# A change to a kernel

A Trainium2 kernel in raw Bass. Each change is traced through the code before it is run; then its result is given, and at the end why.

## The inputs

From the reference program:

~~~python
kernel_name = 'mk_macaron_d1_jaxref_r8_5e2197'
~~~

The reference program's inputs, by name, type and shape:

~~~text
L0_attn_x: float32 [2, 512, 256]
L0_attn_wq: float32 [2048, 256]
L0_attn_wk: float32 [512, 256]
L0_attn_wv: float32 [512, 256]
L0_attn_wo: float32 [256, 2048]
L0_ffn_gate_w: float32 [32, 256]
L0_ffn_Wg: float32 [32, 256, 96]
L0_ffn_Wu: float32 [32, 256, 96]
L0_ffn_Wd: float32 [32, 96, 256]
L0_ffn_cWg: float32 [16, 256, 128]
L0_ffn_cWu: float32 [16, 256, 128]
L0_ffn_cWd: float32 [16, 128, 256]
~~~

## The kernel

This version passes the check below. Parts that the changes do not touch are left out, as marked.

~~~python
import numpy as np
import concourse.bass as bass
from concourse import mybir
from contextlib import ExitStack
P = 128
B, S, D = 2, 512, 256
T = B * S
TT = T // P
SB = S // P
KD = D // P
H, HKV, DH = 16, 4, 128
GROUPS = H // HKV
E, TOP_K, MI = 32, 4, 96
NCH, CI = 16, 128
# ... lines 15 to 25 stand in the diff
DEPTH = 2
BEHIND = 7
# ... lines 28 to 34 stand in the diff
    ACT = mybir.ActivationFunctionType
    AX = mybir.AxisListType
    ctx = ExitStack()
    with ctx:
        def sb(name, shape, dt=f32):
            return ctx.enter_context(nc.sbuf_tensor(name, shape, dt))
        def sem(name):
            return ctx.enter_context(nc.semaphore(name))
        def sems(name, n):
            return [sem(f"{name}{i}") for i in range(n)]
        xn_dram = [nc.dram_tensor(f"xn_dram{l}", (T, D), f32).ap() for l in range(2)]
        z_dram = [nc.dram_tensor(f"z_dram{l}", (T * TOP_K + SLOT_TILES * P, D), f32).ap() for l in range(2)]
        w_ch_sb = sb("w_ch_sb", [P, NCH * CH_COLS])
        w_down_sb = sb("w_down_sb", [MI, E * D])
        gate_sb = sb("gate_sb", [P, KD, E])
        x_sb = sb("x_sb", [P, TT, D])
        xn_sb = sb("xn_sb", [P, TT, D])
# ... lines 52 to 67 stand in the diff
        rvar = sb("rvar", [P, TT])
        rstd = sb("rstd", [P, TT])
# ... lines 70 to 72 left out
        ixf = sb("ixf", [P, TT, TOP_K])
        member2 = sb("member2", [P, 2, TT, E], f16)
        member = sb("member", [P, TT, E], f16)
        top_rel = sb("top_rel", [P, TT, TOP_K])
# ... lines 77 to 87 stand in the diff
        slot_qi = sb("slot_qi", [P, TT * TOP_K], i32)
# ... lines 89 to 98 stand in the diff
        dest_empty = sb("dest_empty", [P, QW])
        dest = sb("dest", [P, QW], i32)
        rot = sb("rot", [P, 2, S])
        cos_sb, sin_sb = rot[:, 0, :], rot[:, 1, :]
        wkv_sb = sb("wkv_sb", [P, 2, KD, DH])
        wk_sb, wv_sb = wkv_sb[:, 0, :, :], wkv_sb[:, 1, :, :]
        wq_all = sb("wq_all", [P, 2, KD, DH])
        wq_sb = [wq_all[:, u, :, :] for u in range(2)]
        wo_all = sb("wo_all", [P, 2, D])
# ... lines 108 to 110 left out
        rope = sb("rope", [P, 4, S])
        rope_a, rope_b = [rope[:, u, :] for u in range(2)], [rope[:, 2 + u, :] for u in range(2)]
        kqT = sb("kqT", [P, 4, S])
# ... lines 114 to 125 left out
        with nc.sbuf_tensor("w_exp_sb", [P, E * EXP_COLS], f32) as w_exp_sb:
# ... lines 127 to 139 left out
        w_whole = {("q", u): wq_all[:, u, :, :].rearrange("p k n -> p (k n)") for u in range(2)}
        w_whole |= {("o", u): wo_sb[u] for u in range(2)}
# ... lines 142 to 150 stand in the diff
        act = [rot[:, 1, u * WI:(u + 1) * WI] for u in range(2)]
        actT = [wkv_sb[:, u, :, :] for u in range(2)]
        y_sb = [probs_all[:, u * D:(u + 1) * D] for u in range(YB)]
        z_rooms = [kqT[:, 0:2, :].rearrange("p a s -> p (a s)"), kqT[:, 2:4, :].rearrange("p a s -> p (a s)"),
# ... lines 155 to 160 stand in the diff
        dest_hot = kqT[:, 0, 0:TOP_K * QW].rearrange("p (k q) -> p k q", q=QW)
# ... lines 162 to 168 stand in the diff
        gate_in, const_in = sem("gate_in"), sem("const_in")
        x_loaded = sems("x_loaded", TT)
        w_in = sems("w_in", NCH)
        dve_step = sem("dve_step")
        rvar_ready, rstd_ready = sem("rvar_ready"), sem("rstd_ready")
        xn_ready, xnT_mm, xnT_copied = sem("xn_ready"), sem("xnT_mm"), sem("xnT_copied")
        xn_stored = sems("xn_stored", 2)
        logits_mm = sem("logits_mm")
        top_ready, index_ready, rel_ready, exp_ready = sem("top_ready"), sem("index_ready"), sem("rel_ready"), sem("exp_ready")
# ... lines 178 to 188 stand in the diff
        results_stored = sem("results_stored")
        xgT_ready = sems("xgT_ready", 2)
        h_mm, silu_ready, act_ready = sems("h_mm", 2), sems("silu_ready", 2), sems("act_ready", 2)
        actT_mm, actT_ready = sems("actT_mm", 2), sems("actT_ready", 2)
        y_mm, y_copied = sems("y_mm", 2), sem("y_copied")
        z_in, z_scaled, x_part = sems("z_in", ZB), sem("z_scaled"), sem("x_part")
        x_done = sem("x_done")
        out_stored = sem("out_stored")
        kv_in, wq_in, wo_in, decay_in = sem("kv_in"), sems("wq_in", 2), sems("wo_in", 2), sems("decay_in", 2)
        kv_copied = sem("kv_copied")
        idle_ready = sem("idle_ready")
        proj_mm, rope_read, roped = sem("proj_mm"), sem("rope_read"), sem("roped")
        scores_mm, masked = sem("scores_mm"), sems("masked", 2)
# ... lines 202 to 208 stand in the diff
        def uses(l, t, s, buffers):
            return (l * SLOT_TILES + t - s + buffers - 1) // buffers
        def skip(eng, l, t, rings):
            for ring in rings:
                for s, signal in enumerate(ring):
                    eng.wait_ge(signal, uses(l, t, s, len(ring)))
# ... lines 215 to 233 stand in the diff
            if n < 0:
                return [("q", 0, 0), ("k", 0, 0), ("v", 0, 0), ("v", 0, 1), ("k", 0, 1), ("t", 0, 0)]
# ... lines 236 to 262 left out
        def load_results(sp, l, between=None):
            sp.wait_ge(results_stored, l + 1)
            for i in range(TT):
                n = l * TT + i
                if between and i == ZB:
                    between()
                if n >= ZB:
# ... lines 270 to 275 stand in the diff
                sp.dma_start(x_sb[:, i, :], x_in[i * P:(i + 1) * P, :]).then_inc(x_loaded[i], 16)
                if i == 1:
                    sp.dma_start(ident_sb[:], ident[:, :]).then_inc(gate_in, 16)
                    sp.dma_start(gate_sb[:], gate[:, :, :]).then_inc(gate_in, 16)
# ... lines 280 to 304 stand in the diff
                sp.dma_start(wk_sb, wk[g, :, :]).then_inc(kv_in, 16)
                sp.dma_start(wv_sb, wv[g, :, :]).then_inc(kv_in, 16)
            def load_head(h):
                u = h % 2
                if h >= 2:
                    sp.wait_ge(proj_mm, order.index(("q", 2 * (h - 2) + 1, 1)) + 1)
                sp.dma_start(wq_sb[u], wq[h, :, :]).then_inc(wq_in[u], 16)
                if h >= 2:
                    sp.wait_ge(pv_mm, B * (h - 1))
                sp.dma_start(decay_sb[u], decay[h, :, :]).then_inc(decay_in[u], 16)
                if h >= 2:
                    sp.wait_ge(wo_mm, 2 * (h - 1))
                sp.dma_start(wo_sb[u], wo[h, :, :]).then_inc(wo_in[u], 16)
            def first_loads():
                load_kv(0)
                load_head(0)
                sp.dma_start(cos_sb, cos[:, :]).then_inc(const_in, 16)
                sp.dma_start(sin_sb, sin[:, :]).then_inc(const_in, 16)
            load_results(sp, 0, first_loads)
            for h in range(1, H):
                load_head(h)
                if h % GROUPS == 1 and h // GROUPS + 1 < HKV:
# ... lines 327 to 333 stand in the diff
                sp.dma_start(out[i * P:(i + 1) * P, :], x_sb[:, i, :]).then_inc(out_stored, 16)
            sp.wait_ge(out_stored, 16 * TT)
        def split_lo(pool, key):
            buffer = split_buffer(key)
            pool.wait_ge(w_split_hi, split_order.index(key) + 1)
            nc.gpsimd.tensor_tensor(w_lo[buffer], w_whole[buffer], w_hi[buffer].bitcast(f32),
                                    ALU.subtract).then_inc(w_split, 1)
        def one_hot_r(eng, n):
            return eng.tensor_scalar(hot_r[:, n, :], iota16_sb[:], slot_r[:, n:n + 1], None, ALU.is_equal)
        def moe_pool(pool, l):
# ... lines 344 to 347 left out
            pool.wait_ge(ids_ready, l + 1)
            def gather(t):
# ... lines 350 to 356 stand in the diff
                if t == 0:
# ... lines 358 to 364 stand in the diff
                    gather(t)
                    if t >= LAG:
                        scatter(t - LAG)
            def drain(t):
                for u in range(t - LAG, t):
                    scatter(u)
                for u in range(YB):
# ... lines 372 to 378 stand in the diff
                if i < TT:
                    pool.wait_ge(z_scaled, n + 1)
                    nc.gpsimd.tensor_tensor(x_sb[:, i, :], x_sb[:, i, :], z_sb[n % ZB][:, TOP_K - 1, :], ALU.add).then_inc(x_part, 1)
# ... lines 382 to 384 left out
                if l == 0 and i >= lag:
                    pool.wait_ge(xnT_copied, TT + i - lag + 1)
                    cols = slice((i - lag) * P, (i - lag + 1) * P)
                    nc.gpsimd.tensor_tensor(xnT_lo[:, :, cols], xnT[:, :, cols], xnT_hi[:, :, cols].bitcast(f32),
                                            ALU.subtract).then_inc(xnT_split, 1)
        @block.gpsimd
        def _(pool):
# ... lines 392 to 458 left out
        def norm_act(act_e, s, beside=None):
            def transposed(i):
# ... lines 461 to 465 left out
                rows = xT_ps[n % 2][:, 0:D].rearrange("p (k t) -> p k t", k=KD)
# ... lines 467 to 490 left out
                transposed(i)
        def moe_act(act_e, l, beside=None):
# ... lines 493 to 499 stand in the diff
                act_e.wait_ge(act_ready[s], n)
                nc.scalar.activation(silu_g[s], h_ps[s][:, 0:WI], ACT.Silu).then_inc(silu_ready[s], 1)
            def results_out(t):
                s, n = slot_of(l, t)
                act_e.wait_ge(y_mm[s], n + 1)
                y, _ = slot_of(l, t, YB)
                if t >= YB:
                    act_e.wait_ge(y_scattered[l][t % YB], t // YB * 16)
                nc.scalar.activation(y_sb[y], y_ps[s][:, 0:D], ACT.Copy).then_inc(y_copied, 1)
            def tiles(a, b):
                for t in range(a, b):
                    silu(t)
                    if t >= 2:
                        results_out(t - 2)
            def drain(t):
                results_out(t - 2)
# ... lines 516 to 522 stand in the diff
            norm_act(act_e, 1)
            copy_projected(act_e, ("v", 0, 0))
# ... lines 525 to 551 left out
        def norm_dve(dve, tick, s, beside=None):
            done = {}
            def after(key):
                if key in done:
                    dve.wait_ge(dve_step, done[key])
            def add(i, k):
# ... lines 558 to 606 left out
        def route_dve(dve, tick, link, l):
            if l == 0:
                dve.wait_ge(const_in, 16 * N_CONST)
            def members(a, b):
# ... lines 611 to 614 left out
                for h in range(2):
                    ins = nc.vector.tensor_tensor(member2[:, h, a:b, :], chosen[:, a:b, 2 * h, :], chosen[:, a:b, 2 * h + 1, :], ALU.add)
# ... lines 617 to 626 left out
            top_index(dve, l, TT - 1)
            members(TT - 2, TT).then_inc(member_ready, 1)
# ... lines 629 to 655 stand in the diff
            hot_q4 = hot_q.rearrange("p (t k) q -> p t k q", k=TOP_K)
            for k in range(TOP_K):
                equal = tick(nc.vector.tensor_tensor(hot_q4[:, :, k, :], iota16_sb[:, 0:QW].unsqueeze(1).broadcast_to([P, TT, QW]),
                                                     slot_q4[:, :, k].unsqueeze(2).broadcast_to([P, TT, QW]), ALU.is_equal))
                for n in pairs[k * TT:(k + 1) * TT]:
                    if n not in pool_hot:
                        one_hot_r(nc.vector, n).then_inc(hot_r_by_dve, 1)
# ... lines 663 to 677 stand in the diff
            link(nc.vector.tensor_reduce(dest_k[:], dest_hot.rearrange("p k q -> p q k"), AX.X, ALU.add))
            link(nc.vector.scalar_tensor_tensor(dest_k[:], ids_sum[:], float(TOP_K), dest_k[:], ALU.mult, ALU.add))
            nc.vector.scalar_tensor_tensor(dest[:], dest_k[:], -float(TOP_K), dest_empty[:], ALU.add, ALU.add).then_inc(dest_ready, 1)
# ... lines 681 to 690 left out
        def experts_dve(dve, l):
            def rows_in(t):
                g, gn = slot_of(l, t, XG)
                s, n = slot_of(l, t)
                dve.wait_ge(xg_used[g], gn + 1)
                dve.wait_ge(h_mm[s], n)
                nc.vector.tensor_copy(xgT[s], xT_ps[s][:, 0:D].rearrange("p (k t) -> p k t", k=KD)).then_inc(xgT_ready[s], 1)
            def hidden_in(t):
                s, n = slot_of(l, t)
                dve.wait_ge(actT_mm[s], n + 1)
                dve.wait_ge(y_mm[s], n)
                nc.vector.tensor_copy(actT[s][0:MI, 0, :], aT_ps[s][0:MI, 0:P])
                nc.vector.tensor_copy(actT[s][:, 1, :], aT_ps[s][:, P:2 * P]).then_inc(actT_ready[s], 1)
            def product(t):
                s, n = slot_of(l, t)
                dve.wait_ge(silu_ready[s], n + 1)
                dve.wait_ge(actT_mm[s], n)
                nc.vector.tensor_tensor(act[s][:, 0:MI], silu_g[s][:, 0:MI], h_ps[s][:, WI:WI + MI], ALU.mult)
                nc.vector.scalar_tensor_tensor(act[s][:, MI:WI], silu_g[s][:, MI:WI], SMALL_SCALE,
                                               h_ps[s][:, WI + MI:2 * WI], ALU.mult, ALU.mult).then_inc(act_ready[s], 1)
            def tiles(a, b):
                for t in range(a, b):
                    rows_in(t)
                    if t >= 2:
                        hidden_in(t - 2)
                    if t >= 1:
                        product(t - 1)
            def drain(t):
                hidden_in(t - 2)
# ... lines 720 to 728 stand in the diff
                dve.wait_ge(x_part, n + 1)
            return nc.vector.scalar_tensor_tensor(x_sb[:, i, :], z_sb[n % ZB][:, k, :], wgt[:, i, k:k + 1], x_sb[:, i, :],
                                                  ALU.mult, ALU.add)
        def attention_dve(dve):
            dve.wait_ge(const_in, 16 * (N_CONST + 2))
            def rotate(p):
# ... lines 735 to 737 left out
                dve.wait_ge(proj_mm, order.index(p) + 1)
# ... lines 739 to 745 left out
            def mask(n, c):
# ... lines 747 to 751 left out
                for a, b in ((0, HALF), (HALF, PAIR)):
                    ins = nc.vector.tensor_tensor(probs[c][:, a:b], sc_ps[c][:, a:b], decay_sb[h % 2][:, 0:b - a], ALU.mult)
# ... lines 754 to 775 left out
        def _(dve):
# ... lines 777 to 781 left out
            def link(ins):
                dve.wait_ge(dve_step, tick(ins))
# ... lines 784 to 793 left out
            for i in range(0, TT, 2):
                last = {}
# ... lines 796 to 807 left out
        def transpose_rows(pe, s, after=None):
# ... lines 809 to 820 left out
        def moe_pe(pe, l):
            def logits(i):
# ... lines 823 to 825 left out
                for k in range(KD):
                    ins = nc.tensor.matmul(logit_ps[i][:, 0:E], xnT[:, k, i * P:(i + 1) * P], gate_sb[:, k, :],
                                           start=(k == 0), stop=(k == KD - 1))
                ins.then_inc(logits_mm, 1)
            transpose_rows(pe, 2 * l, logits)
# ... lines 831 to 838 stand in the diff
                n = i * TOP_K + k
                if i == 0:
                    pe.wait_ge(hot_q_ready, l * TOP_K + k + 1)
                for signal, made in ((hot_r_by_dve, dve_hot), (hot_r_by_pool, pool_hot)):
                    if n in made:
                        pe.wait_ge(signal, l * len(made) + made.index(n) + 1)
                ins = nc.tensor.matmul(ids_ps[:, k * QW:(k + 1) * QW], hot_r[:, n, :], hot_q[:, n, :],
                                       start=(i == 0), stop=(i == TT - 1))
# ... lines 847 to 856 stand in the diff
                s, n = slot_of(l, t)
                pe.wait_ge(xg_ready[l][t % XG], (t // XG + 1) * 16)
                pe.wait_ge(xgT_ready[s], n)
# ... lines 860 to 876 stand in the diff
                pe.wait_ge(act_ready[s], n + 1)
# ... lines 878 to 922 stand in the diff
                at = order.index(p)
                if at == 5:
                    pe.wait_ge(kv_copied, 2)
                elif at >= 5 and order[at - 1] in copied:
                    pe.wait_ge(kv_copied, copied.index(order[at - 1]) + 1)
                elif at >= 5:
                    pe.wait_ge(rope_read, rotated.index(order[at - 1]) + 1)
# ... lines 930 to 991 left out
            def output(n):
# ... lines 993 to 997 left out
                for t in range(SB):
                    cols = slice(t * P, (t + 1) * P)
                    for o, w in ((oT_hi, hi), (oT_lo, hi), (oT_hi, lo)):
                        ins = nc.tensor.matmul(res_ps[(n % B) * SB + t], o[n % 2][:, cols], w, start=False, stop=False,
                                               skip_group_check=True)
# ... lines 1003 to 1032 left out
        def _(pe):
# ... lines 1034 to 1039 left out
def _constants():
# ... lines 1041 to 1045 left out
    cos = np.concatenate([c, c], 0)
    sin = np.concatenate([s, -s], 0)
# ... lines 1048 to 1051 left out
    decay = np.concatenate([within, to_query], 2).astype(f)
    key = (np.arange(P)[:, None, None] + P * np.arange(2)[None, None, :]).astype(f)
    key_decay = np.exp(-lam[None, :, None] * (HALF - 1 - key)).astype(f).reshape(P, 2 * H)
    ident = np.eye(P, dtype=f)
# ... lines 1056 to 1066 stand in the diff
    from concourse import mybir as _mybir
    from concourse.bass_utils import run_bass_kernel_spmd as _run
    def contract_first(w, heads):
        w = np.asarray(w)
# ... lines 1071 to 1083 stand in the diff
    nc = _bacc.Bacc("TRN2", target_bir_lowering=False, num_devices=1)
    args = {}
    for name, a in arrays.items():
        arrays[name] = a = np.ascontiguousarray(a)
# ... lines 1088 to 1092 left out
~~~

## The check

Each version is built for the chip and then run in the instruction-level simulator with its race detector on. The run must end, and the outputs must be finite and agree with the reference within bounds. A version can fail by a data race, a semaphore race, a deadlock, NaN or inf, wrong values, a read of memory that it has not written, or a refusal by the build. The simulator fills memory that was never written with NaN and refuses most reads of bytes that still belong to an earlier tile. The race detector takes semaphore waits and drains, with what follows from them, as order. Queue order serves between TensorE's matmuls and transposes, except in the row-tile case below; on another engine it does not order a compute instruction's write after an earlier compute instruction's read, whatever the distance. It also counts as data races, when nothing orders them, two engines on one PSUM bank and 32-partition quadrant, reads included; two matmuls from different row tiles of one tiling mode into one bank and quadrant; and two Pool instructions in which different Q7 cores both read or both write the same 16 partitions, the cores being counted from each operand's start partition. A wait on an engine's compute instruction covers its earlier compute instructions. Most reads of SBUF or PSUM bytes last written under another tensor's name are refused, padding included.

## Change 1, to the kernel above

~~~diff
--- before.py
+++ after.py
@@ -15,11 +15,16 @@
 SMALL_SCALE = 0.05
 EPS = 1e-5
 PAIRS = TT * TOP_K
-SLOT_TILES = PAIRS + E - 1
-MIN_TILES = T * TOP_K // P
-GROUP = 2
-QW = SLOT_TILES + 1
-LOAD = 4
+GRAIN = P // 4
+GRAINS = (T * TOP_K - TOP_K * P) // GRAIN
+SLOT_TILES = E + GRAINS // 4
+MIN_TILES = E + 4
+GROUP = 4
+QW = 64
+STAGED = 12
+FIRST = (13, 18, 23, 28)
+SEQ = [q for e in range(E) for q in [e, *(E + i for i, after in enumerate(FIRST) if after == e)]] + list(range(E + len(FIRST), SLOT_TILES))
+QUAD_AT = [SEQ.index(E + q) for q in range(SLOT_TILES - E)]
 XG, YB, ZB = 4, 4, 6
 LAG = 8
 HALF = S // 2
@@ -28,7 +33,7 @@
 WI = MI + CI
 EXP_COLS = KD * 2 * MI
 CH_COLS = KD * 2 * CI + D
-def macaron_kernel(nc, x_in, gate, w_exp, w_ch, w_down, wq, wk, wv, wo, decay, key_decay, cos, sin, ident, tri, iotas, iota16, scan_keep, out):
+def macaron_kernel(nc, x_in, gate, w_exp, w_ch, w_down, wq, wk, wv, wo, decay, key_decay, cos, sin, ident, tri, iotas, iota16, out):
     f32, f16, i32, u32 = mybir.dt.float32, mybir.dt.float16, mybir.dt.int32, mybir.dt.uint32
     f32r = mybir.dt.float32r
     ALU = mybir.AluOpType
@@ -52,16 +57,14 @@
         xnT = sb("xnT", [P, KD, T])
         ident_sb = sb("ident_sb", [P, P])
         tri_sb = sb("tri_sb", [P, 2, P], f16)
-        iotas_sb = sb("iotas_sb", [P, E + TT + TT + TOP_K + 1 + QW])
+        iotas_sb = sb("iotas_sb", [P, E + TT + TOP_K + 1 + QW])
         iota_e = iotas_sb[:, 0:E]
-        thr_sb = iotas_sb[:, E:E + TT]
-        tok1 = iotas_sb[:, E + TT:E + 2 * TT]
-        iota_k = iotas_sb[:, E + 2 * TT:E + 2 * TT + TOP_K]
-        part = iotas_sb[:, E + 2 * TT + TOP_K:][:, 0:1]
-        dump = iotas_sb[:, E + 2 * TT + TOP_K + 1:]
+        tok1 = iotas_sb[:, E:E + TT]
+        iota_k = iotas_sb[:, E + TT:E + TT + TOP_K]
+        part = iotas_sb[:, E + TT + TOP_K:][:, 0:1]
+        dump = iotas_sb[:, E + TT + TOP_K + 1:]
         iota16_sb = sb("iota16_sb", [P, P], f16)
         idle_ones = sb("idle_ones", [P, P])
-        scan_keep_sb = sb("scan_keep_sb", [P, E * TT])
         stats = sb("stats", [P, 2, 6])
         mv = sb("mv", [P, TT, 2])
         var_eps = sb("var_eps", [P, TT])
@@ -77,11 +80,14 @@
         top_exp = sb("top_exp", [P, TT, TOP_K])
         top_sum = sb("top_sum", [P, TT])
         wgt = sb("wgt", [P, TT, TOP_K])
-        ntile = sb("ntile", [P, E])
-        ntile_incl = sb("ntile_incl", [P, E])
-        ntile_excl = sb("ntile_excl", [P, E])
+        beyond = sb("beyond", [P, E], i32)
+        grains_i = sb("grains_i", [P, E], i32)
+        grains = sb("grains", [P, E])
+        grains_incl = sb("grains_incl", [P, E])
+        grains_excl = sb("grains_excl", [P, E])
         ones_e = sb("ones_e", [P, E])
-        slot_base = sb("slot_base", [P, E, TT])
+        moved = sb("moved", [P, E])
+        slot_moved = sb("slot_moved", [P, TT, E])
         slot_te = sb("slot_te", [P, TT, E])
         slotf = sb("slotf", [P, TT * TOP_K])
         slot_ix = sb("slot_ix", [P, TT * TOP_K], i32)
@@ -89,10 +95,11 @@
         slot_ri = sb("slot_ri", [P, TT * TOP_K], i32)
         slot_q = sb("slot_q", [P, TT * TOP_K])
         slot_r = sb("slot_r", [P, TT * TOP_K])
-        n_used = sb("n_used", [1, 1], i32)
-        tile_ge = sb("tile_ge", [QW, E])
-        tile_e = sb("tile_e", [QW, 1])
-        tile_ec = sb("tile_ec", [1, 2, QW], i32)
+        grains_up = sb("grains_up", [1, 1], i32)
+        n_quads = sb("n_quads", [1, 1], i32)
+        grain_ge = sb("grain_ge", [GRAINS, E])
+        grain_e = sb("grain_e", [GRAINS, 1])
+        grain_ec = sb("grain_ec", [1, 2, GRAINS], i32)
         ids = sb("ids", [P, QW], i32)
         ids_sum = sb("ids_sum", [P, QW])
         dest_k = sb("dest_k", [P, QW])
@@ -142,9 +149,6 @@
         w_whole |= {("k", 0): wkv_sb[:, 0, :, :].rearrange("p k n -> p (k n)")}
         w_hi, w_lo = [{key: room[:, (a + 5 * b) * D:(a + 5 * b + 1) * D] for a, key in enumerate(w_whole)} for b in range(2)]
         chosen = probs_all[:, 0:TT * TOP_K * E].rearrange("p (t k e) -> p t k e", t=TT, k=TOP_K)
-        over = wo_all[:, 0, :].rearrange("p (e t) -> p e t", t=TT)
-        tot_incl, tot_excl = [wq_all[:, a, :, :].rearrange("p k n -> p (k n)").rearrange("p (e t) -> p e t", t=TT)
-                              for a in range(2)]
         xg = [decay_all[:, u // 2, (u % 2) * D:(u % 2 + 1) * D] for u in range(XG)]
         xgT = [oT_all[:, u * D:(u + 1) * D].rearrange("p (k t) -> p k t", k=KD) for u in range(2)]
         silu_g = [rot[:, 0, u * WI:(u + 1) * WI] for u in range(2)]
@@ -155,6 +159,10 @@
                    rope[:, 0:2, :].rearrange("p a s -> p (a s)"), rope[:, 2:4, :].rearrange("p a s -> p (a s)"),
                    oT_all[:, :], probs_all[:, 0:TOP_K * D]]
         z_sb = [room.rearrange("p (k d) -> p k d", d=D) for room in z_rooms]
+        kqT_flat, rope_flat, xnT_flat = [a[:, :, :].rearrange("p a s -> p (a s)") for a in (kqT, rope, xnT)]
+        exp_staged = [xnT_flat[:, j * EXP_COLS:(j + 1) * EXP_COLS] for j in range(4)]
+        ch_staged = [(kqT_flat, rope_flat)[j // 2][:, j % 2 * CH_COLS:(j % 2 + 1) * CH_COLS] for j in range(4)]
+        down_staged = [(kqT_flat, rope_flat)[j // 2][0:MI, 2 * CH_COLS + j % 2 * D:2 * CH_COLS + (j % 2 + 1) * D] for j in range(4)]
         hot_r = rope[:, :, :].rearrange("p a s -> p (a s)").bitcast(f16).rearrange("p (n r) -> p n r", r=P)
         hot_q = v_all[:, :].bitcast(f16).rearrange("p (n q) -> p n q", q=QW)
         slot_pick = oT_all[:, :].rearrange("p (t k e) -> p t k e", t=TT, k=TOP_K)
@@ -162,7 +170,7 @@
         bank = [ctx.enter_context(nc.psum_tensor(f"bank{i}", [P, 512], f32)) for i in range(8)]
         xT_ps = [bank[0], bank[1]]
         logit_ps = [bank[2 + i % 6] for i in range(TT)]
-        rank_ps, tot_ps, ids_ps, tile_ps = bank[3], bank[4], bank[5], bank[6]
+        rank_ps, ids_ps, grain_ps = bank[3], bank[5], bank[6]
         h_ps, aT_ps, y_ps = [bank[2], bank[3]], [bank[4], bank[5]], [bank[6], bank[7]]
         o_ps, sc_ps = bank[1], [bank[2], bank[3]]
         res_ps = [bank[4 + i // 2][:, (i % 2) * D:(i % 2 + 1) * D] for i in range(TT)]
@@ -178,11 +186,11 @@
         member_ready, rank_mm = sem("member_ready"), sem("rank_mm")
         used_ready = sem("used_ready")
         slot_r_ready, hot_r_by_pool, hot_q_ready = sem("slot_r_ready"), sem("hot_r_by_pool"), sem("hot_q_ready")
-        hot_r_by_dve, tile_e_ready, tile_e_mm = sem("hot_r_by_dve"), sem("tile_e_ready"), sem("tile_e_mm")
-        ids_mm, ids_ready, tiles_ready, dest_ready = sem("ids_mm"), sem("ids_ready"), sem("tiles_ready"), sem("dest_ready")
+        hot_r_by_dve, grain_e_ready, grain_e_mm = sem("hot_r_by_dve"), sem("grain_e_ready"), sem("grain_e_mm")
+        ids_mm, ids_ready, grains_ready, dest_ready = sem("ids_mm"), sem("ids_ready"), sem("grains_ready"), sem("dest_ready")
         w_split_hi, w_split, xnT_split, o_split = sem("w_split_hi"), sem("w_split"), sem("xnT_split"), sem("o_split")
         w_reloaded = sem("w_reloaded")
-        w_ready = sem("w_ready")
+        staged = sems("staged", 2)
         xg_used = sems("xg_used", XG)
         xg_ready = [sems(f"xg_ready{l}_", XG) for l in range(2)]
         y_scattered = [sems(f"y_scattered{l}_", YB) for l in range(2)]
@@ -202,7 +210,7 @@
         v_scaled, q_scaled = sem("v_scaled"), sem("q_scaled")
         pv_mm, o_copied, wo_mm = sem("pv_mm"), sem("o_copied"), sem("wo_mm")
         x2_copied = sem("x2_copied")
-        N_CONST = 5
+        N_CONST = 4
         def slot_of(l, t, buffers=2):
             n = l * SLOT_TILES + t
             return n % buffers, n // buffers
@@ -215,19 +223,19 @@
                     left = uses(l + 1, 0, s, len(ring)) - uses(l, t, s, len(ring))
                     if left:
                         eng.sem_inc(signal, left)
-        def tiles_used(eng, l):
+        def quads_used(eng, l):
             eng.wait_ge(used_ready, l + 1)
-            return eng.value_load(n_used[0:1, 0:1], min_val=MIN_TILES, max_val=SLOT_TILES)
-        def grouped(eng, used, tiles, drain, t=MIN_TILES):
+            return eng.value_load(n_quads[0:1, 0:1], min_val=0, max_val=SLOT_TILES - E)
+        def grouped(eng, quads, tiles, drain, t=MIN_TILES):
             if t >= SLOT_TILES:
                 drain(SLOT_TILES)
                 return
             end = min(t + GROUP, SLOT_TILES)
-            with eng.If(used > t):
+            with eng.If(quads <= t - E):
+                drain(t)
+            with eng.Else():
                 tiles(t, end)
-                grouped(eng, used, tiles, drain, end)
-            with eng.Else():
-                drain(t)
+                grouped(eng, quads, tiles, drain, end)
         UNITS, GU = H * B, GROUPS * B
         def projections(n, place):
             g, m = n // GU, n % GU
@@ -270,6 +278,29 @@
                     sp.wait_ge(x_done, n - ZB + 1)
                 sp.dma_start(z_sb[n % ZB], z_dram[l][i * P * TOP_K:(i + 1) * P * TOP_K, :]
                              .rearrange("(p k) d -> p k d", k=TOP_K)).then_inc(z_in[n % ZB], 16)
+        def stage_quads(sp, l):
+            sp.wait_ge(grains_ready, l + 1)
+            sp.wait_ge(ids_ready, l + 1)
+            def stage(q):
+                if q >= 1:
+                    s, n = slot_of(l, QUAD_AT[q - 1])
+                    sp.wait_ge(y_mm[s], n + 1)
+                (_, es), (_, cs) = [nc.values_load_multi_w_load_instructions(
+                    grain_ec[0:1, i, 4 * q:4 * q + 4], engines=(mybir.EngineType.SP,), min_val=0, max_val=most,
+                    skip_runtime_bounds_check_because="clamped to E - 1") for i, most in ((0, E - 1), (1, NCH - 1))]
+                for j in range(4):
+                    sp.dma_start(exp_staged[j], w_exp[bass.ds(es[j], 1), :, :].rearrange("e p n -> p (e n)")).then_inc(staged[l], 16)
+                for j in range(4):
+                    sp.dma_start(ch_staged[j], w_ch[bass.ds(cs[j], 1), :, :].rearrange("c p n -> p (c n)")).then_inc(staged[l], 16)
+                for j in range(4):
+                    sp.dma_start(down_staged[j], w_down[bass.ds(es[j], 1), :, :].rearrange("e p n -> p (e n)")).then_inc(staged[l], 16)
+            def tiles(a, b):
+                for q in range(a - E, b - E):
+                    stage(q)
+            def drain(t):
+                pass
+            tiles(E, MIN_TILES)
+            grouped(sp, quads_used(sp, l), tiles, drain)
         @block.sync
         def _(sp):
             for i in range(TT):
@@ -280,25 +311,17 @@
             sp.dma_start(tri_sb[:], tri[:, :, :]).then_inc(const_in, 16)
             sp.dma_start(iota16_sb[:], iota16[:, :]).then_inc(const_in, 16)
             sp.dma_start(iotas_sb[:], iotas[:, :]).then_inc(const_in, 16)
-            sp.dma_start(scan_keep_sb[:], scan_keep[:, :]).then_inc(const_in, 16)
             sp.dma_start(key_decay_sb[:], key_decay[:, :]).then_inc(const_in, 16)
             def load_chunk(c):
-                sp.dma_start(w_exp_sb[:, 2 * c * EXP_COLS:2 * (c + 1) * EXP_COLS], w_exp[c, :, :]).then_inc(w_in[c], 16)
+                sp.dma_start(w_exp_sb[:, 2 * c * EXP_COLS:2 * (c + 1) * EXP_COLS].rearrange("p (e n) -> p e n", e=2), w_exp[2 * c:2 * c + 2, :, :].rearrange("e p n -> p e n")).then_inc(w_in[c], 16)
                 sp.dma_start(w_ch_sb[:, c * CH_COLS:(c + 1) * CH_COLS], w_ch[c, :, :]).then_inc(w_in[c], 16)
-                sp.dma_start(w_down_sb[:, c * 2 * D:(c + 1) * 2 * D], w_down[c, :, :]).then_inc(w_in[c], 16)
-            def count_chunk(c):
-                sp.wait_ge(w_in[c], 48)
-                sp.sem_inc(w_ready, 1)
-            for c in range(NCH - BEHIND):
+                sp.dma_start(w_down_sb[:, c * 2 * D:(c + 1) * 2 * D].rearrange("p (e n) -> p e n", e=2), w_down[2 * c:2 * c + 2, :, :].rearrange("e p n -> p e n")).then_inc(w_in[c], 16)
+            for c in range(NCH):
+                if c >= NCH - BEHIND:
+                    sp.wait_ge(xg_ready[0][max(0, c - (NCH - XG))], 16)
+                    sp.wait_ge(w_in[c - DEPTH], 48)
                 load_chunk(c)
-            for c in range(NCH - BEHIND - DEPTH):
-                count_chunk(c)
-            for c in range(NCH - BEHIND, NCH):
-                sp.wait_ge(xg_ready[0][max(0, c - (NCH - XG))], 16)
-                count_chunk(c - DEPTH)
-                load_chunk(c)
-            for c in range(NCH - DEPTH, NCH):
-                count_chunk(c)
+            stage_quads(sp, 0)
             def load_kv(g):
                 if g >= 1:
                     sp.wait_ge(proj_mm, max(order.index((kind, g - 1, 1)) for kind in "kv") + 1)
@@ -327,7 +350,9 @@
                     load_kv(h // GROUPS + 1)
             sp.wait_ge(wo_mm, UNITS)
             for c in range(NCH):
-                sp.dma_start(w_exp_sb[:, 2 * c * EXP_COLS:2 * (c + 1) * EXP_COLS], w_exp[c, :, :]).then_inc(w_reloaded, 16)
+                sp.dma_start(w_exp_sb[:, 2 * c * EXP_COLS:2 * (c + 1) * EXP_COLS].rearrange("p (e n) -> p e n", e=2),
+                             w_exp[2 * c:2 * c + 2, :, :].rearrange("e p n -> p e n")).then_inc(w_reloaded, 16)
+            stage_quads(sp, 1)
             load_results(sp, 1)
             for i in range(TT):
                 sp.wait_ge(x_done, TT + i + 1)
@@ -350,7 +375,7 @@
                 s, n = slot_of(l, t, XG)
                 pool.wait_ge(xg_used[s], n)
                 pool.indirect_dma_start(out=xg[s], out_offset=None, in_=xn_dram[l][:, :],
-                                        in_offset=bass.IndirectOffsetOnAxis(ap=ids[:, t:t + 1], axis=0)
+                                        in_offset=bass.IndirectOffsetOnAxis(ap=ids[:, SEQ[t]:SEQ[t] + 1], axis=0)
                                         ).then_inc(xg_ready[l][t % XG], 16)
             def scatter(t):
                 s, n = slot_of(l, t, YB)
@@ -358,7 +383,7 @@
                     pool.wait_ge(dest_ready, l + 1)
                 pool.wait_ge(y_copied, l * SLOT_TILES + t + 1)
                 pool.indirect_dma_start(out=z_dram[l][:, :],
-                                        out_offset=bass.IndirectOffsetOnAxis(ap=dest[:, t:t + 1], axis=0),
+                                        out_offset=bass.IndirectOffsetOnAxis(ap=dest[:, SEQ[t]:SEQ[t] + 1], axis=0),
                                         in_=y_sb[s], in_offset=None).then_inc(y_scattered[l][t % YB], 16)
             def tiles(a, b):
                 for t in range(a, b):
@@ -372,7 +397,7 @@
                     pool.wait_ge(y_scattered[l][u], 16 * uses(0, t, u, YB))
                 pool.sem_inc(results_stored, 1)
             tiles(0, MIN_TILES)
-            grouped(pool, tiles_used(pool, l), tiles, drain)
+            grouped(pool, quads_used(pool, l), tiles, drain)
             lag = 0 if l else 5
             for i in range(TT + lag):
                 n = l * TT + i
@@ -493,7 +518,6 @@
             norm_act(act_e, 2 * l, beside)
             act_e.wait_ge(rel_ready, l + 1)
             nc.scalar.activation(top_exp[:], top_rel[:], ACT.Exp).then_inc(exp_ready, 1)
-            used = tiles_used(act_e, l)
             def silu(t):
                 s, n = slot_of(l, t)
                 act_e.wait_ge(h_mm[s], n + 1)
@@ -516,7 +540,7 @@
                 results_out(t - 1)
                 skip(act_e, l, t, [silu_ready, [y_copied]])
             tiles(0, MIN_TILES)
-            grouped(act_e, used, tiles, drain)
+            grouped(act_e, quads_used(act_e, l), tiles, drain)
         @block.scalar
         def _(act_e):
             moe_act(act_e, 0)
@@ -629,27 +653,25 @@
             nc.vector.tensor_tensor(top_rel[:], top[:, :, 0:TOP_K], top[:, :, 0:1].broadcast_to([P, TT, TOP_K]),
                                     ALU.subtract).then_inc(rel_ready, 1)
             dve.wait_ge(rank_mm, l + 1)
-            tot = tot_ps[:, 0:TT * E].rearrange("p (e t) -> p e t", t=TT)
-            link(nc.vector.tensor_tensor_scan(tot_incl.rearrange("p e t -> p (e t)"), scan_keep_sb[:],
-                                              tot_ps[:, 0:TT * E], 0.0, ALU.mult, ALU.add))
-            nc.vector.tensor_tensor(tot_excl, tot_incl, tot, ALU.subtract)
-            link(nc.vector.tensor_tensor(over, tot_incl[:, :, TT - 1:TT].broadcast_to([P, E, TT]),
-                                         thr_sb.unsqueeze(1).broadcast_to([P, E, TT]), ALU.is_gt))
-            link(nc.vector.tensor_reduce(ntile[:], over, AX.X, ALU.add))
-            link(nc.vector.tensor_tensor_scan(ntile_incl[:], ones_e[:], ntile[:], 0.0, ALU.mult, ALU.add))
-            nc.vector.tensor_copy(n_used[:], ntile_incl[0:1, E - 1:E]).then_inc(used_ready, 1)
-            link(nc.vector.tensor_tensor(ntile_excl[:], ntile_incl[:], ntile[:], ALU.subtract))
-            link(nc.vector.scalar_tensor_tensor(slot_base[:], ntile_excl[:].unsqueeze(2).broadcast_to([P, E, TT]), float(P),
-                                                tot_excl, ALU.mult, ALU.add))
-            link(nc.vector.tensor_tensor(slot_te[:], rank_ps[:, 0:TT * E].rearrange("p (t e) -> p t e", t=TT),
-                                         slot_base[:].rearrange("p e t -> p t e"), ALU.add))
+            rank = rank_ps[:, 0:TT * E].rearrange("p (t e) -> p t e", t=TT)
+            link(nc.vector.tensor_scalar(beyond[:], rank_ps[:, TT * E:(TT + 1) * E], float(GRAIN - 1 - P), 0.0, ALU.add, ALU.max))
+            link(nc.vector.tensor_single_scalar(grains_i[:], beyond[:], 5, ALU.arith_shift_right))
+            link(nc.vector.tensor_copy(grains[:], grains_i[:]))
+            link(nc.vector.tensor_tensor_scan(grains_incl[:], ones_e[:], grains[:], 0.0, ALU.mult, ALU.add))
+            nc.vector.tensor_scalar(grains_up[:], grains_incl[0:1, E - 1:E], 3.0, None, ALU.add)
+            link(nc.vector.tensor_tensor(grains_excl[:], grains_incl[:], grains[:], ALU.subtract))
+            nc.vector.tensor_single_scalar(n_quads[:], grains_up[:], 2, ALU.arith_shift_right).then_inc(used_ready, 1)
+            link(nc.vector.tensor_scalar(moved[:], grains_excl[:], float(GRAIN), float((E - 1) * P), ALU.mult, ALU.add))
+            link(nc.vector.scalar_tensor_tensor(slot_moved[:], rank, float(P), moved[:].unsqueeze(1).broadcast_to([P, TT, E]),
+                                                ALU.is_ge, ALU.mult))
+            link(nc.vector.tensor_tensor(slot_te[:], rank, slot_moved[:], ALU.add))
             link(nc.vector.tensor_tensor(slot_pick, chosen, slot_te[:].unsqueeze(2).broadcast_to([P, TT, TOP_K, E]),
                                          ALU.mult))
             link(nc.vector.tensor_reduce(slotf[:], slot_pick.rearrange("p t k e -> p (t k) e"), AX.X, ALU.add))
             link(nc.vector.tensor_copy(slot_ix[:], slotf[:]))
             nc.vector.tensor_single_scalar(slot_qi[:], slot_ix[:], 7, ALU.arith_shift_right)
             link(nc.vector.tensor_single_scalar(slot_ri[:], slot_ix[:], P - 1, ALU.bitwise_and))
-            nc.vector.tensor_copy(slot_q[:], slot_qi[:])
+            nc.vector.tensor_tensor(slot_q[:], ixf[:].rearrange("p t k -> p (t k)"), slot_qi[:], ALU.max)
             nc.vector.tensor_copy(slot_r[:], slot_ri[:]).then_inc(slot_r_ready, 1)
             dve.wait_ge(slot_r_ready, l + 1)
             slot_q4 = slot_q[:].rearrange("p (t k) -> p t k", k=TOP_K)
@@ -663,15 +685,15 @@
                 dve.wait_ge(dve_step, equal)
                 nc.vector.tensor_tensor(hot_q4[:, :, k, :], hot_q4[:, :, k, :], tok1.unsqueeze(2).broadcast_to([P, TT, QW]),
                                         ALU.mult).then_inc(hot_q_ready, 1)
-            link(nc.vector.tensor_scalar(tile_ge[:], ntile_incl[0:QW, :], part[0:QW, :], None, ALU.is_le))
-            nc.vector.tensor_reduce(tile_e[:], tile_ge[:], AX.X, ALU.add).then_inc(tile_e_ready, 1)
+            link(nc.vector.tensor_scalar(grain_ge[:], grains_incl[0:GRAINS, :], part[0:GRAINS, :], None, ALU.is_le))
+            nc.vector.tensor_reduce(grain_e[:], grain_ge[:], AX.X, ALU.add).then_inc(grain_e_ready, 1)
             ids4 = ids_ps[:, 0:TOP_K * QW].rearrange("p (k q) -> p k q", q=QW)
             dve.wait_ge(ids_mm, l + 1)
             link(nc.vector.tensor_reduce(ids_sum[:], ids4.rearrange("p k q -> p q k"), AX.X, ALU.add))
             nc.vector.tensor_scalar(ids[:], ids_sum[:], -1.0, 0.0, ALU.add, ALU.max).then_inc(ids_ready, 1)
-            dve.wait_ge(tile_e_mm, l + 1)
-            link(nc.vector.tensor_scalar(tile_ec[:, 0, :], tile_ps[0:1, 0:QW], float(E - 1), None, ALU.min))
-            nc.vector.tensor_single_scalar(tile_ec[:, 1, :], tile_ec[:, 0, :], 1, ALU.arith_shift_right).then_inc(tiles_ready, 1)
+            dve.wait_ge(grain_e_mm, l + 1)
+            link(nc.vector.tensor_scalar(grain_ec[:, 0, :], grain_ps[0:1, 0:GRAINS], float(E - 1), None, ALU.min))
+            nc.vector.tensor_single_scalar(grain_ec[:, 1, :], grain_ec[:, 0, :], 1, ALU.arith_shift_right).then_inc(grains_ready, 1)
             link(nc.vector.scalar_tensor_tensor(dest_hot, ids4, 0.0, iota_k.unsqueeze(2).broadcast_to([P, TOP_K, QW]),
                                                 ALU.is_gt, ALU.mult))
             nc.vector.scalar_tensor_tensor(dest_empty[:], ids_sum[:], 0.0, dump, ALU.is_equal, ALU.mult)
@@ -720,9 +742,8 @@
                 product(t - 1)
                 hidden_in(t - 1)
                 skip(dve, l, t, [xgT_ready, actT_ready, act_ready])
-            used = tiles_used(dve, l)
             tiles(0, MIN_TILES)
-            grouped(dve, used, tiles, drain)
+            grouped(dve, quads_used(dve, l), tiles, drain)
         def combine(dve, l, i, k):
             n = l * TT + i
             if k == 0:
@@ -831,8 +852,12 @@
             pe.wait_ge(member_ready, l + 1)
             pe.wait_ge(const_in, 16 * N_CONST)
             mem = member[:].rearrange("p t e -> p (t e)")
-            nc.tensor.matmul(rank_ps[:, 0:TT * E], tri_sb[:, 0, :], mem, start=True, stop=True)
-            nc.tensor.matmul(tot_ps[:, 0:TT * E], tri_sb[:, 1, :], member[:].rearrange("p t e -> p e t"), start=True, stop=True).then_inc(rank_mm, 1)
+            nc.tensor.matmul(rank_ps[:, 0:TT * E], tri_sb[:, 0, :], mem, start=True, stop=False, skip_group_check=True)
+            for i in range(TT):
+                later = rank_ps[:, (i + 1) * E:(TT + 1) * E].rearrange("p (t e) -> p t e", e=E)
+                ins = nc.tensor.matmul(later, tri_sb[:, 1, :], member[:, i:i + 1, :].broadcast_to([P, TT - i, E]),
+                                       start=False, stop=(i == TT - 1), skip_group_check=True)
+            ins.then_inc(rank_mm, 1)
             keep_busy(12)
             dve_hot = [n for n in pairs if n not in pool_hot]
             for k, i in [(k, i) for k in range(TOP_K) for i in range(TT)]:
@@ -847,10 +872,10 @@
                 if i % 2 == 0:
                     keep_busy(1)
             ins.then_inc(ids_mm, 1)
-            pe.wait_ge(tile_e_ready, l + 1)
-            nc.tensor.transpose(tile_ps[0:1, 0:QW], tile_e[:, 0:1], ident_sb[0:QW, 0:QW]).then_inc(tile_e_mm, 1)
+            pe.wait_ge(grain_e_ready, l + 1)
+            nc.tensor.transpose(grain_ps[0:1, 0:GRAINS], grain_e[:, 0:1], ident_sb[0:GRAINS, 0:GRAINS]).then_inc(grain_e_mm, 1)
             keep_busy(20)
-            pe.wait_ge(tiles_ready, l + 1)
+            pe.wait_ge(grains_ready, l + 1)
             pe.wait_ge(ids_ready, l + 1)
             def rows_T(t):
                 g, gn = slot_of(l, t, XG)
@@ -860,17 +885,29 @@
                 for k in range(KD):
                     ins = nc.tensor.transpose(xT_ps[s][:, k * P:(k + 1) * P], xg[g][:, k * P:(k + 1) * P], ident_sb[:])
                 ins.then_inc(xg_used[g], 1)
-            def up(t, e, c):
+            def row_groups(t):
+                if SEQ[t] < E:
+                    e, c = SEQ[t], SEQ[t] // 2
+                    return [(slice(0, P), w_exp_sb[:, e * EXP_COLS:(e + 1) * EXP_COLS], w_ch_sb[:, c * CH_COLS:(c + 1) * CH_COLS],
+                             w_down_sb[:, e * D:(e + 1) * D])]
+                return [(slice(j * GRAIN, (j + 1) * GRAIN), exp_staged[j], ch_staged[j], down_staged[j]) for j in range(4)]
+            def up(t):
                 s, n = slot_of(l, t)
                 pe.wait_ge(xgT_ready[s], n + 1)
                 pe.wait_ge(act_ready[s], n)
+                if SEQ[t] >= E:
+                    pe.wait_ge(staged[l], 16 * STAGED * (SEQ[t] - E + 1))
                 h2 = h_ps[s][:, 0:2 * WI].rearrange("p (a n) -> p a n", a=2)
                 for k in range(KD):
-                    w = w_exp_sb[:, bass.ds(e * EXP_COLS + k * 2 * MI, 2 * MI)]
-                    nc.tensor.matmul(h2[:, :, 0:MI], xgT[s][:, k, :], w.rearrange("p (a n) -> p a n", a=2), start=(k == 0), stop=(k == KD - 1))
+                    for rows, w_e, w_c, w_d in row_groups(t):
+                        nc.tensor.matmul(h2[rows, :, 0:MI], xgT[s][:, k, rows],
+                                         w_e[:, k * 2 * MI:(k + 1) * 2 * MI].rearrange("p (a n) -> p a n", a=2),
+                                         start=(k == 0), stop=(k == KD - 1))
                 for k in range(KD):
-                    w = w_ch_sb[:, bass.ds(c * CH_COLS + k * 2 * CI, 2 * CI)]
-                    ins = nc.tensor.matmul(h2[:, :, MI:WI], xgT[s][:, k, :], w.rearrange("p (a n) -> p a n", a=2), start=(k == 0), stop=(k == KD - 1))
+                    for rows, w_e, w_c, w_d in row_groups(t):
+                        ins = nc.tensor.matmul(h2[rows, :, MI:WI], xgT[s][:, k, rows],
+                                               w_c[:, k * 2 * CI:(k + 1) * 2 * CI].rearrange("p (a n) -> p a n", a=2),
+                                               start=(k == 0), stop=(k == KD - 1))
                 ins.then_inc(h_mm[s], 1)
             def act_T(t):
                 s, n = slot_of(l, t)
@@ -878,45 +915,37 @@
                 pe.wait_ge(actT_ready[s], n)
                 nc.tensor.transpose(aT_ps[s][0:MI, 0:P], act[s][:, 0:MI], ident_sb[:])
                 nc.tensor.transpose(aT_ps[s][:, P:2 * P], act[s][:, MI:WI], ident_sb[:]).then_inc(actT_mm[s], 1)
-            def down(t, e, c):
+            def down(t):
                 s, n = slot_of(l, t)
                 pe.wait_ge(actT_ready[s], n + 1)
                 if l * SLOT_TILES + t >= 2:
                     pe.wait_ge(y_copied, l * SLOT_TILES + t - 1)
-                nc.tensor.matmul(y_ps[s][:, 0:D], actT[s][0:MI, 0, :], w_down_sb[:, bass.ds(e * D, D)], start=True, stop=False)
-                nc.tensor.matmul(y_ps[s][:, 0:D], actT[s][:, 1, :],
-                                 w_ch_sb[:, bass.ds(c * CH_COLS + KD * 2 * CI, D)],
-                                 start=False, stop=True).then_inc(y_mm[s], 1)
-            held = {}
+                for rows, w_e, w_c, w_d in row_groups(t):
+                    nc.tensor.matmul(y_ps[s][rows, 0:D], actT[s][0:MI, 0, rows], w_d[0:MI, :], start=True, stop=False)
+                for rows, w_e, w_c, w_d in row_groups(t):
+                    ins = nc.tensor.matmul(y_ps[s][rows, 0:D], actT[s][:, 1, rows], w_c[:, KD * 2 * CI:], start=False, stop=True)
+                ins.then_inc(y_mm[s], 1)
             def tiles(a, b):
                 for t in range(a, b):
                     rows_T(t)
                     if t >= 2:
                         act_T(t - 2)
                     if t >= 3:
-                        down(t - 3, *held[t - 3])
-                    if t % LOAD == 0:
-                        (_, es), (_, cs) = [nc.values_load_multi_w_load_instructions(
-                            tile_ec[0:1, i, t:t + LOAD], engines=(mybir.EngineType.PE,), min_val=0, max_val=most,
-                            skip_runtime_bounds_check_because="clamped to E - 1") for i, most in ((0, E - 1), (1, NCH - 1))]
-                        for j in range(LOAD):
-                            held[t + j] = es[j], cs[j]
-                        if l == 1 and t == 0:
-                            pe.wait_ge(w_reloaded, 16 * NCH)
-                        if l == 0:
-                            last = pe.value_load(tile_ec[0:1, 1, t + LOAD - 1:t + LOAD], min_val=0, max_val=NCH - 1)
-                            pe.wait_ge(w_ready, last + 1)
-                    up(t, *held[t])
+                        down(t - 3)
+                    if l == 0 and SEQ[t] < E and SEQ[t] % 2 == 0:
+                        pe.wait_ge(w_in[SEQ[t] // 2], 48)
+                    if l == 1 and t == 0:
+                        pe.wait_ge(w_reloaded, 16 * NCH)
+                    up(t)
             def drain(t):
                 act_T(t - 2)
-                down(t - 3, *held[t - 3])
+                down(t - 3)
                 act_T(t - 1)
-                down(t - 2, *held[t - 2])
-                down(t - 1, *held[t - 1])
+                down(t - 2)
+                down(t - 1)
                 skip(pe, l, t, [xg_used, h_mm, actT_mm, y_mm])
-            used = tiles_used(pe, l)
             tiles(0, MIN_TILES)
-            grouped(pe, used, tiles, drain)
+            grouped(pe, quads_used(pe, l), tiles, drain)
         def attention_pe(pe):
             def project(p):
                 kind, n, b = p
@@ -1056,11 +1085,10 @@
     tri = np.stack([np.triu(np.ones((P, P)), 1), np.ones((P, P))], 1).astype(np.float16)
     p = np.arange(P)[:, None]
     row = lambda a: np.tile(a, (P, 1))
-    iotas = np.concatenate([row(np.arange(E)), row(P * np.arange(TT)), p + P * np.arange(TT)[None, :] + 1, row(np.arange(TOP_K)),
+    iotas = np.concatenate([row(np.arange(E)), p + P * np.arange(TT)[None, :] + 1, row(np.arange(TOP_K)),
                             p, TOP_K * T + p + P * np.arange(QW)[None, :] + TOP_K], 1).astype(f)
     iota16 = row(np.arange(P)).astype(np.float16)
-    keep = np.tile(np.tile(np.r_[0.0, np.ones(TT - 1)], E), (P, 1)).astype(f)
-    return dict(decay=decay, key_decay=key_decay, cos=cos, sin=sin, ident=ident, tri=tri, iotas=iotas, iota16=iota16, scan_keep=keep)
+    return dict(decay=decay, key_decay=key_decay, cos=cos, sin=sin, ident=ident, tri=tri, iotas=iotas, iota16=iota16)
 def kernel(L0_attn_x, L0_attn_wq, L0_attn_wk, L0_attn_wv, L0_attn_wo, L0_ffn_gate_w, L0_ffn_Wg, L0_ffn_Wu, L0_ffn_Wd,
            L0_ffn_cWg, L0_ffn_cWu, L0_ffn_cWd):
     import concourse.bacc as _bacc
@@ -1071,13 +1099,13 @@
         return w.reshape(heads, -1, KD, P).transpose(0, 3, 2, 1).reshape(heads, P, -1)
     wg, wu, wd = np.asarray(L0_ffn_Wg), np.asarray(L0_ffn_Wu), np.asarray(L0_ffn_Wd)
     cg, cu, cd = np.asarray(L0_ffn_cWg), np.asarray(L0_ffn_cWu), np.asarray(L0_ffn_cWd)
-    up = np.stack([wg, wu], 2).reshape(NCH, 2, KD, P, 2 * MI).transpose(0, 3, 1, 2, 4).reshape(NCH, P, -1)
+    up = np.stack([wg, wu], 2).reshape(E, KD, P, 2 * MI).transpose(0, 2, 1, 3).reshape(E, P, -1)
     cup = np.stack([cg, cu], 2).reshape(NCH, KD, P, 2 * CI).transpose(0, 2, 1, 3).reshape(NCH, P, -1)
     arrays = dict(
         x_in=np.asarray(L0_attn_x).reshape(T, D),
         gate=np.asarray(L0_ffn_gate_w).reshape(E, KD, P).transpose(2, 1, 0),
         w_exp=up, w_ch=np.concatenate([cup, cd], 2),
-        w_down=wd.reshape(NCH, 2, MI, D).transpose(0, 2, 1, 3).reshape(NCH, MI, 2 * D),
+        w_down=wd,
         wq=contract_first(L0_attn_wq, H), wk=contract_first(L0_attn_wk, HKV), wv=contract_first(L0_attn_wv, HKV),
         wo=np.asarray(L0_attn_wo).reshape(D, H, DH).transpose(1, 2, 0),
         **_constants())
~~~

### Trace

1. The diff, hunk by hunk.
- Constants: GRAIN=32, GRAINS=(4096-512)/32=112, SLOT_TILES=60, MIN_TILES=36, GROUP=4, QW=64; SEQ and QUAD_AT added.
- Inputs and tiles: `scan_keep` goes; `iotas` loses 8 columns; `beyond`, `grains*`, `moved`, `slot_moved`, `n_quads`, `grain_ge`, `grain_e` and `grain_ec` arrive.
- Views: `over`, `tot_*` go; `exp_staged` over xnT, `ch_staged` and `down_staged` over kqT and rope.
- PSUM: `tot_ps` goes; bank 3 holds 288 columns of rank; `grain_ps` is bank 6.
- Semaphores: renames, `staged` added, `w_ready` gone, N_CONST 4.
- `grouped`: test inverted, on quads.
- SP: `stage_quads` added, chunk loads reshaped.
- Pool: index columns by `SEQ[t]`. ACT: load of the count moved.
- DVE: new slot arithmetic. PE: accumulated rank, row-group matmuls, no registers.
- Host: layouts of `w_exp`, `w_down`, constants.

2. Does 112 grains suffice? An expert has at most 1024 rows, and m experts past 128 rows satisfy 32(G-m)+m <= 4096-128m. For m=5, G-5 <= 107, so G=112. For m=4, each has at most 28 grains, so 112. For m=6, 109. 28 quads, 60 tiles: the bound holds.

3. Rank. `start=True, stop=False` on columns 0:256 clears the bits of the whole bank in all four quadrants. Trip i=0 writes columns 32:288: columns 32:256 add, and 256:288 have clear bits and are overwritten, as the Trainium skill's PSUM page describes. Trip i=3 writes 128:288 (N=160). Trip i=7 writes 256:288 (N=32), adding. Column block 8 ends as the expert total, block t as the prefix. Values are exact in fp32, and 288 columns fit in one 512-column bank.

4. Slots. `beyond` = max(n-97, 0) and a shift by 5: n=128 gives 31>>5=0, n=129 gives 1, n=160 gives 1. A rank of 128 moves to 128+31*128+32*excl = 4096+32*excl, tile 32 and up. For a rank under 128 the shifted value is 0, and `ALU.max` with `ixf` gives the expert number. `grains_up` has no link itself, but the link on `grains_excl` follows it and covers it before `n_quads` reads it. Right values follow.

5. Loop agreement. SEQ's first 36 entries are 32 experts and quads 0..3 inserted after 13, 18, 23, 28. SP runs `tiles(E, MIN_TILES)` for q=0..3. At t=36 every engine tests quads <= 4, else does tiles 36..39, that is quads 4..7; the last group ends at 60. The `staged` count is 12 DMAs of 16 per quad; PE waits for 192 at quad 0, 384 at quad 1. Quad q+1 is staged after `y_mm` of quad q, so one complete count never mixes with the next. This closes for quads 0..3.

6. Row-group matmuls. Four outputs at partitions 0, 32, 64, 96, M=32, each starting at row 0: column tiles, not row tiles. `start=True` clears only its own quadrant of the bank, so the other three keep their sums. In `down` each quadrant gets start, then the shared-expert add. K=96 then K=128 both start at partition 0. The skill's PSUM page lets column tiles share a bank.

7. Staging bytes. `exp_staged` uses 4*384=1536 of xnT's 2048 columns; `ch_staged` two times 768 and `down_staged` two times 256 fill 2048 of kqT and of rope. Who else uses those bytes then?
- xnT: the logits matmuls read it, and they precede `member_ready`, hence `ids_ready`. Closed.
- rope: `hot_r` spans all of it, read by the ids matmuls. SP's `wait_ge(ids_ready, l + 1)` comes after DVE's wait on `ids_mm`. Closed.
- kqT: `dest_hot = kqT[:, 0, 0:TOP_K * QW]`, which is kqT_flat columns 0:256. `ch_staged[0]` is kqT_flat columns 0:768. They overlap by 256 columns on all 128 partitions.

8. Is `dest_hot` finished when SP stages quad 0? DVE's order is: `ids` with `.then_inc(ids_ready, 1)`; `grain_ec[:, 0, :]`; `grain_ec[:, 1, :]` with `.then_inc(grains_ready, 1)`; only then `scalar_tensor_tensor(dest_hot, ids4, ...)`, `dest_empty`, and `tensor_reduce(dest_k[:], dest_hot...)`, ending in `.then_inc(dest_ready, 1)`. SP's waits are `grains_ready >= l+1` and `ids_ready >= l+1`, both signalled before `dest_hot` is written. `stage(0)` has no `y_mm` wait because `if q >= 1` skips it.

9. Could an earlier SP wait carry the order in layer 0? The chunk loop waits on `xg_ready[0][0..3] >= 16`, for gathers t=0..3. Those follow `ids_ready`, and `xg_used[s] >= 0` passes at once. `dest_ready` is waited on only in `scatter(0)`, reached at t=8, after those gathers. `w_in` waits concern SP's own loads. None is after `dest_hot`. In layer 1 the waits before are `wo_mm` and earlier, then the same two. The four `exp_staged` DMAs issued first are issue order only, which gives no order against DVE's accesses of `dest_hot`.

10. So the DMA into `ch_staged[0]` and the DVE write and reduction read of `dest_hot` on the same bytes have no order between them. If the DVE write lands later, expert weights are damaged too. This is independent of the number of quads, since quad 0 is always staged.

11. Remaining places. `load_results` writes kqT and rope after `results_stored`, past the last expert tile. PE's `w_in[SEQ[t] // 2] >= 48` covers each even expert's chunk, odd ones following it. The first scatter of `dest[:, SEQ[t]]` stays under row 4096+7680. `n_quads` in layer 1 is rewritten after attention, which needs SP loads issued after SP's read. No second fault shows here for quads 0..3.

12. Weighing: arithmetic, counts and banks agree; the kqT overlap is unordered on every schedule and the detector judges order, not timing. The forecast is a data race between SP's staging DMA into kqT and DVE's `dest_hot`.

Verdict before the run: it fails with a data race (chance of passing: 5 in 100).

### Result

The version failed with a data race.

~~~text
RaceCondition: Single-core race (core 0)
WRITE(kqT) without proper synchronization with prior op READ(kqT) which is DVE instruction #121, but this WRITE is only synchronized with DVE instructions through #118. The current op is SDMA packets on HWDGE queue of SP (qSPDynamicHW) engines 0,1,2,3,4,5,6,7,8,9,10,11,12,13,14,15 (#66 on engine 0).
Prior Instruction I-8333 : DVE TensorReduce out=[dt.float32@dest_k_set:[[64, 128], [1, 64]]] in=[dt.float32@kqT_set:[[2048, 128], [1, 64], [64, 4]]] op=AluOpType.add axis=AxisListType.X  update:S[dve_step]++1
Current Instruction I-172 :  SP DMACopy out=[dt.float32@kqT_set:[[2048, 128], [1, 768]], R64[SP_bcreg0_lo:SP_bcreg0_hi]] in=[dt.float32@w_ch_set:R[SP_tmp_170][[768, 128], [1, 768]], R64[SP_bcreg0_lo:SP_bcreg0_hi]] queue=qSPDynamicHW mode=Copy oob_is_err=True cce_op=AluOpType.bypass single_packet=False ant_dge_precooked=True  update:S[staged0]+=16
~~~

## Trying a fix

Steps 7 to 10 found this: I-172, SP's 768-column `ch_staged[0]` DMA into kqT, is ordered only through DVE #118, while I-8333, the `dest_k` reduction of `dest_hot`, is DVE #121. The repair must make SP wait for `dest_ready`, which follows that reduction and also covers `ids` and `grain_ec`.

~~~diff
--- before.py
+++ after.py
@@ -281,5 +281,5 @@
         def stage_quads(sp, l):
             sp.wait_ge(grains_ready, l + 1)
-            sp.wait_ge(ids_ready, l + 1)
+            sp.wait_ge(dest_ready, l + 1)
             def stage(q):
                 if q >= 1:
~~~

`dest_ready` comes after DVE's write and reduction of `dest_hot` in each layer, and DVE reaches it without any staged weight, so the wait closes the race and adds no cycle. It follows `ids_ready` on DVE, so rope and xnT stay covered. Counts and space do not change. The remaining risk is a fault hidden behind the first, in the row-group matmuls, the nested branches or left-out users of xnT and kqT. Chance of passing: 80 in 100.

The patched version passed the check.

The pass confirms that the `dest_ready` wait closes the race and that no later fault stops the check; the patched version was not run on a chip. The patch cures the fault. It also holds back the `exp_staged` copies into xnT, which do not touch `dest_hot`, so their possible overlap with its reduction is given up. "The repair must" is too strong: another wait of SP's that covers the `dest_k` reduction, on `dve_step` for example, would order the pair too, and the wait could stand before the `ch_staged` loop; no run tried either.

## Why change 1 failed

The deciding rule is the check's: order comes from semaphore waits and drains, with what follows from them, and a wait on an engine's compute instruction covers its earlier compute instructions. SP's two waits are for increments that DVE makes before it writes and reads `dest_hot`, so they cover neither access. Before the change, SP's next write to these bytes was in `load_results`, behind `results_stored`. Pool raises that after its scatters, and `scatter(0)` waits for `dest_ready`.

A chip could be harmed: the Trainium skill's overview page says engines synchronize only through semaphores. An early copy corrupts the scatter destinations, or a late `dest_hot` write corrupts staged weights.

The trace in hindsight. The forecast was right. Step 8 decided it, with the overlap from step 7; step 9 shut out earlier waits.

Recounted: TOP_K * QW = 256 and CH_COLS = 768 agree with the widths of the read and the write in the message. 12 * 16 = 192 per quad, 288 rank columns, 112 grains and 60 tiles also hold. Step 1's "no registers" for PE is too broad: the weight registers go, but `grouped(pe, quads_used(pe, l), tiles, drain)` still loads the quad count with `value_load`.

The failing run stopped at the race and left step 11's "No second fault shows" open. The patched version passed the check with one line changed, which supports that step as far as the check's inputs reach.

To carry over. When a new DMA destination aliases scratch of another engine, check that a wait before the DMA, directly or through other engines, follows the scratch's last access; a semaphore raised earlier in that engine's stream does not cover later instructions.
